# A change to a kernel

A Trainium2 kernel in raw Bass. Each change is traced through the code before it is run; then its result is given, and at the end why.

## The inputs

From the reference program:

~~~python
kernel_name = 'mk_flamingo_gated_d4_seqx_r8_7474b8'
~~~

The reference program's inputs, by name, type and shape:

~~~text
x: float32 [8, 256, 128]
ctx_1024: float32 [8, 256, 128]
g_xattn: float32 [4]
g_ffn: float32 [4]
L0_xattn_W_lin: float32 [256, 128]
L0_xattn_b_lin: float32 [128]
L0_xattn_W_gate: float32 [256, 128]
L0_xattn_b_gate: float32 [128]
L0_ffn_weight: float32 [128, 128]
L0_ffn_bias: float32 [128]
L0_ffn_lora_A: float32 [8, 8, 128]
L0_ffn_lora_B: float32 [8, 128, 8]
L0_ffn_gate_w: float32 [8, 128]
L0_ffn_gate_b: float32 [8]
L1_ffn_Wg: float32 [8, 128]
L1_ffn_W1: float32 [8, 128, 512]
L1_ffn_b1: float32 [8, 512]
L1_ffn_W2: float32 [8, 512, 128]
L1_ffn_b2: float32 [8, 128]
L2_xattn_ln_l_w: float32 [128]
L2_xattn_ln_l_b: float32 [128]
L2_xattn_ln_c_w: float32 [128]
L2_xattn_ln_c_b: float32 [128]
L2_xattn_Wq: float32 [128, 1024]
L2_xattn_Wkv: float32 [128, 2048]
L2_xattn_Wo: float32 [1024, 128]
L2_xattn_bo: float32 [128]
L2_ffn_w_gate: float32 [352, 128]
L2_ffn_w_up: float32 [352, 128]
L2_ffn_w_down: float32 [128, 352]
L3_xattn_Wq: float32 [128, 128]
L3_xattn_bq: float32 [128]
L3_xattn_Wk: float32 [128, 128]
L3_xattn_bk: float32 [128]
L3_xattn_Wv: float32 [128, 128]
L3_xattn_bv: float32 [128]
L3_ffn_router: float32 [128, 8]
L3_ffn_experts_gate: float32 [8, 128, 64]
L3_ffn_experts_up: float32 [8, 128, 64]
L3_ffn_experts_down: float32 [8, 64, 128]
L3_ffn_shared_gate: float32 [128, 128]
L3_ffn_shared_up: float32 [128, 128]
L3_ffn_shared_down: float32 [128, 128]
~~~

## The kernel

This version passes the check below. Parts that the changes do not touch are left out, as marked.

~~~python
import concourse.bass as bass
from concourse import mybir
from contextlib import ExitStack
def flamingo_gated_kernel(nc, A, out):
    from math import exp
    f32, f16, i32, u32 = mybir.dt.float32, mybir.dt.float16, mybir.dt.int32, mybir.dt.uint32
    ALU, ACT, AX = mybir.AluOpType, mybir.ActivationFunctionType, mybir.AxisListType
    P = D = 128
    B, T = A["x"].shape[0], A["x"].shape[1]
    QT = T // P
    TT = QT
    W = TT * P
    NC = B
    S = 3
    IT = (NC - 2) // S
    E = A["L1_ffn_W1"].shape[0]
    I1 = A["L1_ffn_W1"].shape[2]
    M1 = I1 // P
    R = A["L0_ffn_lora_A"].shape[1]
    HD = 64
    INNER = A["L2_xattn_Wq"].shape[1]
    H2 = INNER // HD
    NJ = H2 // 2
# ... lines 24 to 28 left out
    FB = 16
    ctx = ExitStack()
    with ctx:
        def sb(name, shape, dt):
            return ctx.enter_context(nc.sbuf_tensor(name, shape, dt))
        def sem(name):
            return ctx.enter_context(nc.semaphore(name))
# ... lines 36 to 42 left out
        Wh, Wl = sb("weights_hi", [P, cols], f16), sb("weights_lo", [P, cols], f16)
        def wh(name):
            return Wh[:, at[name][0]:at[name][0] + at[name][1]]
        def wl(name):
            return Wl[:, at[name][0]:at[name][0] + at[name][1]]
# ... lines 48 to 51 left out
        BIAS = sb("bias_rows", [P, bcols], f16)
        def bias(name, lo=0, n=None):
            o = bat[name][0] + lo
            return BIAS[:, o:o + (n or bat[name][1])]
        ONES = sb("ones", [P, P], f16)
        IDENT = sb("identity", [P, P], f32)
        IOTA = sb("iota", [P, E], f32)
        DECAY = sb("decay", [P, T], f32)
        EMAX, EMIN = exp(11.0), exp(-11.0)
        MHALF = sb("minus_half", [P, TT], f32)
        PHALF = sb("plus_half", [P, TT], f32)
        GATE = sb("tanh_gates", [P, 2, 4], f32)
        NV = 6 + E * M1
        VEC = sb("vector_columns", [P, NV], f32)
        XIN = [sb(f"x_in{s}", [P, W], f32) for s in range(S)]
        CTX = [sb(f"ctx{s}", [P, W], f32) for s in range(S)]
# ... lines 68 to 71 left out
        WTh = [sb(f"wT_hi{s}", [P, W], f16) for s in range(S)]
        WTl = [sb(f"wT_lo{s}", [P, W], f16) for s in range(S)]
# ... lines 74 to 79 left out
        STAT = [sb(f"stat{s}", [P, TT, 6], f32) for s in range(S)]
        MV = [sb(f"mean_var{s}", [P, TT, 2], f32) for s in range(S)]
        VE = [sb(f"var_eps{s}", [P, TT], f32) for s in range(S)]
        RSTD = [sb(f"rstd{s}", [P, TT], f32) for s in range(S)]
        LG = [sb(f"logits{s}", [P, TT, E], f32) for s in range(S)]
        MX = [sb(f"top{s}", [P, TT, 8], f32) for s in range(S)]
        IX = [sb(f"top_at{s}", [P, TT, 8], u32) for s in range(S)]
        OH = [sb(f"one_hot{s}", [P, 2, TT, E], f32) for s in range(S)]
        RS = [sb(f"router_small{s}", [P, 8, TT], f32) for s in range(S)]
        G = [sb(f"gates{s}", [P, TT, E], f32) for s in range(S)]
        SM = [sb(f"softmax_small{s}", [P, 8, TT], f32) for s in range(S)]
        QB = W // FB
        AREA_WORDS = cols
        AREA = sb("area", [P, AREA_WORDS], f32)
# ... lines 94 to 109 left out
        STAGE = AREA[:, 0:cols]
        NQ = 2 * K2 * D + I2
        LEAK, EXPA = (sb(n, [P, QT, T], f32)[:, :, :] for n in ("leaky", "exp0"))
        EAh, EAl = (sb(n, [P, QT, T], f16)[:, :, :] for n in ("exp0_hi", "exp0_lo"))
        U1 = E * M1 // 2
        NH = 6
        HF, Hh, Hl = area([NH, 2 * W], f32), area([NH, 2 * W], f16), area([NH, 2 * W], f16)
        top[0] = 0
        NK = 3
# ... lines 119 to 121 left out
        NE, NP = 3 * QT, 3 * QT
        EF = area([NE, 2 * T], f32)
        Ph, Pl = area([NP, 2 * T], f16), area([NP, 2 * T], f16)
        OF = area([2, TT, P], f32)
        OTh, OTl = area([NJ, W], f16), area([NJ, W], f16)
        RC = area([2, 2 * QT], f32)
# ... lines 128 to 131 left out
        FH, FM = area([TT, I2], f32), area([TT, I2], f32)
        FHTh, FHTl = area([K2, W], f16), area([K2, W], f16)
        FA, FS = area([TT, I2 // FB], f32), area([TT, I2 // FB], f32)
        top[0] = late
        AT, AF = area([TT, N3], f32), area([TT, N3], f32)
        A3h, A3l = area([K3, W], f16), area([K3, W], f16)
        BANK = [ctx.enter_context(nc.psum_tensor(f"bank{b}", [P, 512], f32)) for b in range(8)]
        FP4 = 10
        ROUTE_A, ROUTE_B = ("a", "a1", "a2", "a3"), ("b", "b1", "b2", "b3", "b4", "b5")
        def route(n):
            return [(n, k) for k in ROUTE_A + ROUTE_B]
        def ln(n, split=True):
            return [(n, "stat"), (n, "apply")] + [(n, "split")] * split
        EARLY = [("ctx", "a"), ("ctx", "b")] + ln("ln_c") + ln("ln_0a") + [
            ("att0", "score"), ("att0", "norm"), ("att0", "exp"), ("att0", "mix"), ("att0", "turn"), ("gates0", "a"), ("gates0", "b")] \
            + ln("ln_0f") + route("logit0") + [("lora0",), ("base0",)] + ln("ln_1a", False) + [("hadamard1",)] \
            + ln("ln_1f") + route("logit1")
        EXPERTS = [("h", 0), ("h", 1), ("h", 2)]
# ... lines 150 to 152 left out
        HEADS = ln("ln_2a", False) + ln("ln_2b")
        HEADS = [t for n, l in enumerate(HEADS) for t in ([l, ("v", n)] if n < 2 * TT else [l])] + [("kq", 0), ("kq", 1)]
# ... lines 155 to 157 left out
        LATE = ln("ln_2f", False) + [("quant2", k) for k in range(FP4)] + [("quant2", "turn")] + [("gateup2", n) for n in range(TT)] \
            + [("quanth", k) for k in range(FP4)] + [("hT", k) for k in range(K2)] + [("down2",)] + ln("ln_3a") + [
            ("k3",), ("q3",), ("v3",), ("att3", "score"), ("att3", "exp"), ("att3", "turn"), ("out3",)] + ln("ln_3f") + route("logit3") + [("ff3", n) for n in range(TT)] + [("aT", k) for k in range(K3)] + [("down3",)]
        SPLITS = {"ctxT", "ln_c", "ln_0a", "ln_0f", "ln_1f", "ln_2b", "ln_3a", "ln_3f", "wT", "lora0", "v", "kq", "oT",
# ... lines 162 to 185 left out
        def lows(step):
            n, k = step[0], step[-1]
            if n == "w":
                return [("kq", k + 2)] * (k + 2 < NJ) + [("oT", k - 5)] * (0 <= k - 5 < NJ)
            if step == ("gates0", "a"):
                return [("wT",)]
            if step == ("att0", "turn") or n == "kq" and k > 1:
                return []
            return [t for t in tiles(step) if t[0] in SPLITS]
        class Count:
            def __init__(self, per_iteration=0, more=0):
                self.per_iteration, self.more = per_iteration, more
            def __mul__(self, n):
                return Count(self.per_iteration * n, self.more * n)
            def __add__(self, n):
                return Count(self.per_iteration, self.more + n)
        class Registers:
            def __init__(self, eng, i, stood=None):
                self.eng, self.i, self.base, self.used, self.stood = eng, i, {}, 0, stood
                self.ring = [eng.alloc_register(name=f"count{k}") for k in range(16)]
            def __call__(self, n):
                if n.per_iteration not in self.base:
                    r = self.base[n.per_iteration] = self.eng.alloc_register(name=f"base{n.per_iteration}")
                    self.eng.reg_mul(r, self.i, n.per_iteration)
                r = self.ring[self.used % 16]
                self.used += 1
                self.eng.reg_add(r, self.base[n.per_iteration], n.more)
                return r
        number = {}
        def no(eng, n):
            return n if isinstance(n, int) else number[eng](n)
        def stand(eng):
            if eng in number:
                eng.sem_inc(number[eng].stood, 1)
        SHARE = 1.0
        ENGINES = ("tensor", "scalar", "vector", "gpsimd")
# ... lines 222 to 234 left out
        def alike(steps):
            return {e: list(steps) for e in ENGINES}
        def merge(heavy, *chains):
            room = [0]
            for name, _ in heavy:
                room.append(room[-1] + (SHARE if name[0] in ("h", "o") else 1))
            out = {}
            starts = []
            for chain in chains:
                at_, t = [], 0
                for name, c in chain:
                    at_.append(t)
                    t += timing(name)[4]
                starts.append([next(n for n in range(len(heavy)) if room[n + 1] * t > x * room[-1]) for x in at_])
            for n, e in enumerate(ENGINES):
                placed = []
                for m, (chain, start) in enumerate(zip(chains, starts)):
                    latest = 0
                    for k, (step, x) in enumerate(zip(chain, start)):
                        latest = min(len(heavy) - 1, max(latest, x + timing(step[0])[n]))
                        turn = placed[-1][1] + 1 if placed and placed[-1][0] == latest and placed[-1][2] == m else 0
                        placed.append((latest, turn, m, step))
                placed.sort(key=lambda v: v[:3])
                out[e] = []
                for x, h in enumerate(heavy):
                    out[e] += [h] + [v[3] for v in placed if v[0] == x]
            return out
        def then(*orders):
            return {e: [step for o in orders for step in o[e]] for e in ENGINES}
        def steps(names, c):
            return [(n, c) for n in names]
        def slot(c, late=True, early=True):
            return merge(steps(EXPERTS + HEADS, c), *[steps(LATE, c - 1)] * late, *[steps(EARLY, c + 1)] * early)
        HEAVY = {"h", "o", "v", "kq", "s", "av", "oT", "proj2", "ln_2b", "set", "vec"}
        HB = 5
        class Part:
# ... lines 271 to 279 left out
                def number_of(kind, t, s):
                    self.total[kind] += 1
                    self.order[kind, t, s] = self.total[kind]
# ... lines 283 to 299 left out
            def count(self, n0, n, k):
                return Count(n, n0 + k) if self.looped else n0 + k
            def tile_no(self, t, s):
                b, k = self.slot[t, s]
                return self.count(self.n0[b], self.n[b], k)
            def high_no(self, t, s):
                return self.count(self.first["high"], self.total["high"], self.order["high", t, s])
            def low_no(self, t, s):
                return self.count(self.first["low"], self.total["low"], self.order["low", t, s])
            def norm_no(self, name, s):
                return self.count(self.first["norm"], self.total["norm"], self.order["norm", name, s])
            def apply_no(self, name, s):
                return self.count(self.first["apply"], self.total["apply"], self.order["apply", name, s])
            def done_no(self):
                return self.count(self.first["part"], 1, 0)
        ROW_W = ["L0g", "L0b", "lora", "L1g"]
        QUANT_W = ["gate2", "up2", "down2"]
        GROUPS = [("L0x",), ("L1a", "L1b"), ("L2q", "L2kv", "L2o"), ("L3q", "L3k", "L3v", "L3r", "L3gate", "L3up", "L3d")]
        PIECES = []
        for g, names in enumerate(GROUPS):
            a, z = at[names[0]][0], at[names[-1]][0] + at[names[-1]][1]
            while a < z:
                n = min(1024, z - a)
                PIECES.append((g, a, n))
                a += n
        pieces = lambda *gs: [("piece", k) for k, p in enumerate(PIECES) if p[0] in gs]
        opening = [("set", n) for n in ROW_W] + [("vec", 0)] + pieces(0)
        start = then(alike(steps(opening, 0)), merge(steps(EARLY, 0), steps(pieces(1), 0)),
                     merge(steps(EXPERTS, 0), steps(EARLY, 1), steps(pieces(2), 0)),
                     merge(steps(HEADS, 0), steps(pieces(3) + [("fp4", k) for k in range(FP4)] + [("set", n) for n in QUANT_W], 0)))
        first = Part(start)
# ... lines 331 to 333 left out
            def __init__(self, part, c):
                self.s, self.n = c % S, Count(S, c) if part.looped else c
        def run(eng, e, step, stood=None):
            for name, c in first.steps[e]:
                step(first, name, Chunk(first, c))
            with eng.Fori(0, IT) as i:
                number[eng] = Registers(eng, i, stood)
                for name, c in main.steps[e]:
                    step(main, name, Chunk(main, c))
            del number[eng]
            for name, c in last.steps[e]:
                step(last, name, Chunk(last, c))
        group_loaded = [sem(f"weights_loaded{g}") for g in range(len(GROUPS))]
        rows_loaded = sem("rows_loaded")
        x_loaded, ctx_loaded, stored = ([sem(f"{n}{s}") for s in range(S)] for n in ("x_loaded", "ctx_loaded", "x_stored"))
        filled = [sem(f"bank_filled{b}") for b in range(8)]
        split_hi = sem("split_high_ready")
        split_lo = sem("split_low_ready")
        EV = {n: sem(n) for n in (
# ... lines 353 to 355 left out
            "exp0", "exp0_high", "exp0_split", "weighted", "gate_tanhs", "diff0", "diff1", "diff3", "two0", "two1", "two3",
            "lora_scaled", "moe_input", "h_ready", "h_high", "h_low", "p_exp", "p_clipped", "p_high", "p_low", "heads_out",
            "x_quant", "tanh2", "h2_quant", "score_max", "p3_ready", "tanh3", "act3", "pads",
            "rec_copied", "expert_added", "base0_used", "proj2_used", "down2_used", "out3_used", "g2_used", "u2_used", "g3_used",
            "u3_used", "logit1_used", "logit3_used")}
        part_done = sem("part_done")
        pool_stood, pe_stood, dve_stood = sem("pool_stood"), sem("tensor_stood"), sem("vector_stood")
        pool_setup = sem("pool_setup")
        dve_step = sem("vector_step")
        def nth(c, n=1, k=0):
            return c.n * n + (k + 1)
        def nth2(c):
            return Count(16, 16 * (c.n.more // S) + 16) if isinstance(c.n, Count) else 16 * (c.n // S) + 16
        def until_filled(eng, p, t, c):
            b = p.slot[t, c.s][0]
            eng.wait_ge(filled[b], no(eng, p.tile_no(t, c.s)))
            return BANK[b]
        def used(p, t, c):
            n, k = t[0], t[1] if len(t) > 1 else 0
            if n in SPLITS:
                return split_lo, p.low_no(t, c.s)
            if n in ("h", "s", "av", "o"):
                of = {"h": U1, "s": NJ * QT, "av": NJ, "o": E}[n]
                return EV[{"h": "h_ready", "s": "p_exp", "av": "heads_out", "o": "expert_added"}[n]], \
                    nth(c, of, k * QT + t[2] if n == "s" else k)
            if n in ("g2", "u2", "g3", "u3", "sh3"):
                return EV[{"sh3": "act3"}.get(n, n + "_used")], nth(c, TT, k)
            return EV[{"vec": "vec_ready", "recT": "rec_copied", "score0": "leaky_ready", "mix0": "weighted", "gates0": "gate_tanhs",
                       "logit0": "lora_scaled", "s3": "p3_ready", "down3": "x_final"}.get(n, n + "_used")], nth(c)
        def until_drained(eng, p, t, c):
            before = p.before[t, c.s]
            if before:
                signal, n = used(p, before[0], Chunk(p, before[1]))
                eng.wait_ge(signal, no(eng, n))
            elif p is not first:
                eng.wait_ge(part_done, no(eng, p.done_no()))
            return BANK[p.slot[t, c.s][0]]
        def bank(p, t, c):
            return BANK[p.slot[t, c.s][0]]
# ... lines 395 to 399 left out
        def st(name, a=0, n=None):
            o = at[name][0] + a
            return STAGE[:, o:o + (n if n is not None else at[name][1])]
        ROWS_WORDS = 4 * D + D + bcols + NQ + 2 * (NQ // FB)
        ROW_AREA = sb("row_area", [P, ROWS_WORDS], f32)
        wcol = [0]
        def work(rows, n):
            wcol[0] += n
            assert wcol[0] <= ROWS_WORDS
            return ROW_AREA[0:rows, wcol[0] - n:wcol[0]]
        ROWS = work(P, 4 * D)
        VROW = work(NV, D)
        BROW = work(1, bcols)
        QROWS = work(P, NQ)
        QMAX, QSCALE = work(P, NQ // FB), work(P, NQ // FB)
        QMAG = AREA[:, at["L2d"][0] + at["L2d"][1] - NQ:at["L2d"][0] + at["L2d"][1]]
        weight_loads = [[] for _ in GROUPS]
        def wload(dst, src):
            weight_loads[wload.group].append((dst, src))
# ... lines 419 to 443 left out
        row_loads = [
            (ROWS[0:E * R, 0:D], A["L0_ffn_lora_A"].rearrange("e r d -> (e r) d")),
            (ROWS[E * R:E * R + E, 0:D], A["L0_ffn_gate_w"]),
            (ROWS[:, D:2 * D], A["L0_ffn_weight"]),
            (ROWS[:, 2 * D:2 * D + E * R].rearrange("p (e r) -> p e r", e=E), A["L0_ffn_lora_B"].rearrange("e o r -> o e r")),
            (ROWS[0:E, 3 * D:4 * D], A["L1_ffn_Wg"])]
# ... lines 450 to 452 left out
        def brow(name, a, n):
            return BROW[0:1, bat[name][0] + a:bat[name][0] + a + n]
# ... lines 455 to 468 left out
        def _(sp):
            def load(c, s):
                sp.wait_ge(EV["x_in_read"], c + 1)
                sp.dma_start(tok(XIN[s]), x_v[:, bass.ds(c * TT, TT), :]).then_inc(x_loaded[s], 16)
                sp.wait_ge(EV["ctx_read"], c + 1)
                sp.dma_start(tok(CTX[s]), c_v[:, bass.ds(c * TT, TT), :]).then_inc(ctx_loaded[s], 16)
            def store(c, s):
                sp.wait_ge(EV["x_final"], c + 1)
                sp.dma_start(o_v[:, bass.ds(c * TT, TT), :], tok(X[s])).then_inc(stored[s], 16)
# ... lines 478 to 480 left out
            for dst, src in row_loads:
                sp.dma_start(dst, src).then_inc(rows_loaded, 16)
            for g, group in enumerate(weight_loads):
                for dst, src in group:
# ... lines 485 to 492 left out
            for s in range(S):
                sp.wait_ge(stored[s], 16 * (1 + len(range(s, NC, S))))
        DPARTS = [(slice(0, P), slice(0, full * D)), (slice(0, I2 - full * P), slice(full * D, K2 * D))]
        ER = E * R
        CS = N3 - 512
# ... lines 498 to 500 left out
        def _(pool):
            zeros = EV["zeros"]
            nc.gpsimd.memset(QROWS[:, 0:2 * K2 * D], 0.0).then_inc(zeros, 1)
            nc.gpsimd.memset(BROW[:, :], 0.0).then_inc(zeros, 1)
            nc.gpsimd.memset(IDENT[:, :], 0.0).then_inc(pool_setup, 1)
            pool.wait_ge(pool_setup, 1)
            nc.gpsimd.affine_select(out=IDENT[:, :], in_=IDENT[:, :], compare_op=ALU.not_equal, fill=1.0, base=0,
                                    pattern=[[-1, P]], channel_multiplier=1)
# ... lines 509 to 516 left out
            i.then_inc(EV["constants"], 1)
            nc.gpsimd.memset(BIAS[:, :], 0.0).then_inc(zeros, 1)
            nc.gpsimd.memset(V1h[:, :, :, HD:HD + 1], 1.0).then_inc(EV["pads"], 1)
            for n, (g, q) in enumerate((g, q) for g in range(2) for q in (QMh, QMl)):
                pool.wait_ge(EV["pads"], n + 1)
                nc.gpsimd.memset(q[(1 - g) * HD:(2 - g) * HD, :, g * T:(g + 1) * T], 0.0).then_inc(EV["pads"], 1)
            def step(p, name, c):
                s, n, k = c.s, name[0], name[-1]
                if n.startswith("ln_") and k == "stat":
                    pool.wait_ge(EV["var_ready"], no(pool, p.norm_no(n, s)))
                    nc.gpsimd.tensor_tensor(RSTD[s][:, :], VE[s][:, :], MHALF[:, :], ALU.pow).then_inc(EV["rstd_ready"], 1)
                if name == ("att0", "norm"):
                    pool.wait_ge(EV["norm_var"], no(pool, nth(c)))
                    nc.gpsimd.tensor_tensor(SM[s][:, 1, :], SM[s][:, 0, :], PHALF[:, :], ALU.pow).then_inc(EV["norm_root"], 1)
                if n == "h":
                    pool.wait_ge(EV["h_ready"], no(pool, nth(c, U1, k)))
                    stand(pool)
                    nc.gpsimd.tensor_scalar(Hh[:, k % NH, :], HF[:, k % NH, :], 1.0, 0.0, ALU.mult, ALU.add)\
                        .then_inc(EV["h_high"], 1)
                    pool.wait_ge(EV["h_high"], no(pool, nth(c, U1, k)))
                    stand(pool)
                    nc.gpsimd.tensor_tensor(Hl[:, k % NH, :], HF[:, k % NH, :], Hh[:, k % NH, :], ALU.subtract)\
                        .then_inc(EV["h_low"], 1)
                if n == "w" and k < NJ:
                    for u in range(k * QT, (k + 1) * QT):
                        pool.wait_ge(EV["p_clipped"], no(pool, nth(c, NJ * QT, u)))
                        stand(pool)
                        nc.gpsimd.tensor_scalar(Ph[:, u % NP, :], EF[:, u % NE, :], 1.0, 0.0, ALU.mult, ALU.add)\
                            .then_inc(EV["p_high"], 1)
                        pool.wait_ge(EV["p_high"], no(pool, nth(c, NJ * QT, u)))
                        stand(pool)
                        nc.gpsimd.tensor_tensor(Pl[:, u % NP, :], EF[:, u % NE, :], Ph[:, u % NP, :], ALU.subtract)\
                            .then_inc(EV["p_low"], 1)
            run(pool, "gpsimd", step, pool_stood)
        @block.scalar
        def _(act):
            def high(p, t, c, dst, rows=slice(0, P), scale=1.0, src=None, last=True, bias=None):
                b = until_filled(act, p, t, c)
                i = nc.scalar.activation(dst, b[rows, 0:W] if src is None else src(b), ACT.Copy if bias is None else ACT.Identity,
                                         scale=scale, **({} if bias is None else {"bias": bias}))
                if last:
                    i.then_inc(split_hi, 1)
            act.wait_ge(rows_loaded, 16 * len(row_loads))
            nc.scalar.activation(GATE[:, :, :], GATE[:, :, :], ACT.Tanh).then_inc(EV["gate_tanh"], 1)
            act.wait_ge(EV["zeros"], 3)
            nc.scalar.copy(BIAS[0:1, :], BROW[0:1, :]).then_inc(EV["bias_high"], 1)
            def step(p, name, c):
                s, n, k = c.s, name[0], name[-1]
                if n == "set":
# ... lines 566 to 576 left out
                if n == "vec":
                    b = until_filled(act, p, name, c)
                    nc.scalar.copy(VEC[:, :], b[:, 0:NV]).then_inc(EV["vec_ready"], 1)
                    act.wait_ge(EV["vec_ready"], 1)
                if n == "piece":
                    g, a, w = PIECES[k]
                    act.wait_ge(group_loaded[g], 16 * len(weight_loads[g]))
                    nc.scalar.copy(Wh[:, a:a + w], STAGE[:, a:a + w]).then_inc(EV["piece_high"], 1)
                if name == ("ctx", "a"):
                    act.wait_ge(EV["constants"], 1)
                    act.wait_ge(ctx_loaded[s], no(act, nth2(c)))
                    nc.scalar.copy(C1h[s][:, :, 0:D], t3(CTX[s])).then_inc(EV["ctx_high"], 1)
                    b = until_filled(act, p, ("ctxT",), c)
                    nc.scalar.activation(TMP[s][:, :], b[:, 0:W], ACT.Square).then_inc(EV["kv_ready"], 1)
                    high(p, ("ctxT",), c, CTh[s][:, :])
                if name == ("ctx", "b"):
                    b = until_filled(act, p, ("recT",), c)
                    nc.scalar.copy(RTOK[s][:, :], b[:, 0:W]).then_inc(EV["rec_copied"], 1)
                if n in ("ln_0a", "ln_0f", "ln_1f", "ln_3a", "ln_3f") and k == "split":
                    high(p, (n,), c, QTh[s][:, :])
# ... lines 597 to 606 left out
                if name == ("att0", "norm"):
                    act.wait_ge(EV["leaky_ready"], no(act, nth(c)))
                    for j in range(QT):
                        i = nc.scalar.activation(EXPA[:, j, :], LEAK[:, j, :], ACT.Square, accum_out=SM[s][:, 2, j:j + 1])
                    i.then_inc(EV["square_ready"], 1)
                if name == ("att0", "exp"):
                    act.wait_ge(EV["norm_scale"], no(act, nth(c)))
                    for j in range(QT):
                        i = nc.scalar.activation(EXPA[:, j, :], LEAK[:, j, :], ACT.Exp, scale=SM[s][:, 3, j:j + 1])
                    i.then_inc(EV["exp0"], 1)
                    act.wait_ge(EV["exp0"], no(act, nth(c)))
                    nc.scalar.copy(EAh, EXPA).then_inc(EV["exp0_high"], 1)
                if name == ("att0", "turn"):
                    high(p, ("wT",), c, WTh[s][:, :])
                if name == ("gates0", "a"):
                    ps = until_filled(act, p, ("gates0",), c)[:, :].rearrange("p (t c d) -> p t c d", t=TT, c=2)
                    nc.scalar.activation(t3(TMP[s]), ps[:, :, 0, :], ACT.Tanh)
                    nc.scalar.activation(t3(TMP2[s]), ps[:, :, 1, :], ACT.Tanh, scale=0.5).then_inc(EV["gate_tanhs"], 1)
                if n.startswith("logit") and k == "a3":
                    act.wait_ge(EV["diff" + n[-1]], no(act, nth(c)))
                    if n == "logit3":
                        nc.scalar.activation(G[s][:, :, :], LG[s][:, :, :], ACT.Exp)
# ... lines 629 to 631 left out
                if n == "h":
                    act.wait_ge(EV["h_low"], no(act, nth(c, U1, k)))
                    b = until_filled(act, p, ("h", k), c)
                    for i in range(2):
                        m = 2 * k + i
                        z = nc.scalar.activation(HF[:, k % NH, i * W:(i + 1) * W], b[:, i * W:(i + 1) * W], ACT.Gelu,
                                                 bias=VEC[:, 6 + m:7 + m], scale=1.0)
                    z.then_inc(EV["h_ready"], 1)
                if n == "v":
                    h = k % 2
                    high(p, name, c, V1h[:, k // 2, h * H2 // 2:(h + 1) * H2 // 2, 0:HD],
                         src=lambda b: b[:, :].rearrange("p (h d) -> p h d", d=HD))
# ... lines 644 to 649 left out
                if n == "s":
                    for i in range(QT):
                        u = k * QT + i
                        act.wait_ge(EV["p_low"], no(act, nth(c, NJ * QT, u)))
                        ps = until_filled(act, p, ("s", k, i), c)
                        nc.scalar.activation(EF[:, u % NE, :], ps[:, :], ACT.Exp).then_inc(EV["p_exp"], 1)
                if n == "w":
                    if 0 <= k - 4 < NJ:
                        high(p, ("oT", k - 4), c, OTh[:, k - 4, :])
                if name == ("quant2", "turn"):
                    high(p, ("quant2",), c, QTh[s][:, :])
                if n == "gateup2":
                    b = until_filled(act, p, ("g2", k), c)
                    nc.scalar.activation(FM[:, k, :], b[:, 0:I2], ACT.Tanh, scale=0.5).then_inc(EV["tanh2"], 1)
                if n == "hT":
                    r = slice(0, min(P, I2 - k * P))
# ... lines 666 to 670 left out
                if name == ("att3", "exp"):
                    act.wait_ge(EV["score_max"], no(act, nth(c)))
                    ps = bank(p, ("s3",), c)
                    for j in range(QT):
# ... lines 675 to 679 left out
                if n == "ff3":
                    b = until_filled(act, p, ("g3", k), c)
                    nc.scalar.activation(AT[:, k, 0:512], b[:, :], ACT.Tanh, scale=0.5).then_inc(EV["tanh3"], 1)
                    b = until_filled(act, p, ("sh3", k), c)
                    nc.scalar.activation(AT[:, k, 512:N3], b[:, 0:CS], ACT.Tanh, scale=0.5).then_inc(EV["tanh3"], 1)
                if n == "aT":
                    high(p, name, c, A3h[:, k, :])
            run(act, "scalar", step)
        @block.vector
        def _(dve):
            V = nc.vector
            count, made = [0], [None]
            def mark(ins, sm=None, value=None):
                if sm is None:
                    count[0] += 1
                    sm, value = dve_step, count[0]
                ins.then_inc(sm, 1)
                made[0] = (sm, value)
            def settle():
                dve.wait_ge(made[0][0], no(dve, made[0][1]))
            def low(p, t, c, dst, hi, src=None, scale=None, done=True, add=None):
                dve.wait_ge(split_hi, no(dve, p.high_no(t, c.s)))
                b = bank(p, t, c)
                v = b[:, 0:W] if src is None else src(b)
                if scale is not None:
                    i = V.scalar_tensor_tensor(dst, v, scale, hi, ALU.mult, ALU.subtract)
                elif add is not None:
                    i = V.scalar_tensor_tensor(dst, v, add, hi, ALU.add, ALU.subtract)
                else:
                    i = V.tensor_tensor(dst, v, hi, ALU.subtract)
                if done:
                    mark(i, split_lo, p.low_no(t, c.s))
            def fp4(src, n, big, amax, scale):
                v = src.rearrange("p (n f) -> p n f", f=FB)
                m = big.rearrange("p (n f) -> p n f", f=FB)
                wide = lambda t: t.unsqueeze(2).broadcast_to([P, n // FB, FB])
                return [lambda: V.tensor_reduce(amax, v, axis=AX.X, op=ALU.max, apply_absolute_value=True),
                        lambda: V.tensor_scalar(scale, amax, 1.0 / 6.0, 1e-12, ALU.mult, ALU.max),
                        lambda: V.reciprocal(amax, scale),
                        lambda: V.tensor_scalar(amax, amax, 1.0 - 2.0 ** -23, None, ALU.mult),
                        lambda: V.tensor_tensor(v, v, wide(amax), ALU.mult),
                        lambda: V.tensor_scalar(big.bitcast(i32), src.bitcast(i32), 0x7F800000, None, ALU.bitwise_and),
                        lambda: V.tensor_scalar(big, big, 1.0, 1.5 * 2.0 ** 22, ALU.max, ALU.mult),
                        lambda: V.tensor_tensor(src, src, big, ALU.add),
                        lambda: V.tensor_tensor(src, src, big, ALU.subtract),
                        lambda: V.tensor_tensor(v, v, wide(scale), ALU.mult)]
# ... lines 726 to 728 left out
            for s in range(S):
                dve.sem_inc(stored[s], 16)
            mark(V.memset(DECAY[:, :], 0.9)); settle()
            dve.wait_ge(EV["bias_high"], 1)
            mark(V.tensor_tensor(BIAS[32:33, :], BROW[0:1, :], BIAS[0:1, :], ALU.subtract)); settle()
            dve.sem_inc(EV["h_low"], NH)
            dve.wait_ge(rows_loaded, 16 * len(row_loads))
            dve.wait_ge(EV["constants"], 1)
            done = {}
            def keep(key):
                done[key] = made[0]
            def need(*keys):
                for v in dict.fromkeys(done[key] for key in keys if key in done):
                    dve.wait_ge(v[0], no(dve, v[1]))
            def route(p, c, n, k, off, stride, factor, full):
                s, t = c.s, (n,)
                need(("route", s))
                if k == "a":
                    b = until_filled(dve, p, t, c)
                    lg = b[:, 0:TT * stride].rearrange("p (t c) -> p t c", c=stride)[:, :, off:off + E]
                    i = V.tensor_copy(LG[s][:, :, :], lg)
                    mark(i) if n == "logit0" else mark(i, EV[n + "_used"], nth(c))
                if k == "a1":
                    stand(dve)
                    for j in range(TT):
                        i = V.max(MX[s][:, j, :], LG[s][:, j, :])
                    mark(i)
                if k == "a2":
                    for j in range(TT):
                        i = V.max_index(IX[s][:, j, :], MX[s][:, j, :], LG[s][:, j, :])
                    mark(i)
                if k == "a3":
                    if full:
                        mark(V.tensor_tensor(LG[s][:, :, :], LG[s][:, :, :], MX[s][:, :, 0:1].broadcast_to([P, TT, E]), ALU.subtract))
                    mark(V.tensor_tensor(RS[s][:, 0, :], MX[s][:, :, 1], MX[s][:, :, 0], ALU.subtract),
                         EV["diff" + n[-1]], nth(c))
                    mark(V.tensor_tensor(OH[s][:, :, :, :], IOTA[:, :].unsqueeze(1).unsqueeze(1).broadcast_to([P, 2, TT, E]),
                                         IX[s][:, :, 0:2].rearrange("p t j -> p j t").unsqueeze(3).broadcast_to([P, 2, TT, E]),
                                         ALU.is_equal))
                if k == "b":
                    dve.wait_ge(EV["two" + n[-1]], no(dve, nth(c)))
                    if full:
                        mark(V.tensor_reduce(RS[s][:, 2, :], G[s][:, :, :], axis=AX.X, op=ALU.add))
                    else:
                        mark(V.tensor_scalar(RS[s][:, 2, :], RS[s][:, 1, :], 1.0, None, ALU.add))
                if k == "b1":
                    mark(V.reciprocal(RS[s][:, 3, :], RS[s][:, 2, :]))
                if k == "b2":
                    mark(V.tensor_scalar(RS[s][:, 3, :], RS[s][:, 3, :], factor, None, ALU.mult))
                if k == "b3":
                    mark(V.tensor_tensor(RS[s][:, 4, :], RS[s][:, 3, :], RS[s][:, 1, :], ALU.mult))
                if k == "b4":
                    mark(V.tensor_tensor(OH[s][:, :, :, :], OH[s][:, :, :, :],
                                         RS[s][:, 3:5, :].unsqueeze(3).broadcast_to([P, 2, TT, E]), ALU.mult))
                if k == "b5":
                    i = V.tensor_tensor(G[s][:, :, :], OH[s][:, 0, :, :], OH[s][:, 1, :, :], ALU.add)
                    mark(i, EV["moe_input"], nth(c)) if n == "logit1" else mark(i)
                keep(("route", s))
            def add_bank(p, t, c, gate):
                need(("X", c.s))
                b, s = until_filled(dve, p, t, c), c.s
                mark(V.scalar_tensor_tensor(X[s][:, :], b[:, 0:W], gate, X[s][:, :], ALU.mult, ALU.add), *used(p, t, c))
                keep(("X", s))
            gx = lambda l: GATE[:, 0, l:l + 1]
            gf = lambda l: GATE[:, 1, l:l + 1]
            def step(p, name, c):
# ... lines 795 to 811 left out
                if n == "vec":
                    dve.wait_ge(EV["vec_ready"], 1)
                    dve.wait_ge(EV["gate_tanh"], 1)
                if n == "piece":
                    g, a, w = PIECES[k]
                    dve.wait_ge(EV["piece_high"], k + 1)
                    mark(V.tensor_tensor(Wl[:, a:a + w], STAGE[:, a:a + w], Wh[:, a:a + w], ALU.subtract), EV["piece_low"], k + 1)
                if n == "fp4":
                    need("rows")
                    i = fp4(QROWS, NQ, QMAG, QMAX, QSCALE)[k]()
# ... lines 822 to 829 left out
                    low(p, ("ctxT",), c, CTl[s][:, :], CTh[s][:, :])
                if n.startswith("ln_"):
                    src, dst = {"ln_c": (CTX[s], TMP[s]), "ln_0a": (XIN[s], Q[s]), "ln_2b": (Q[s], Q[s])}.get(n, (X[s], Q[s]))
                    if k == "stat":
                        need(*{"ln_c": [], "ln_0a": [], "ln_2b": [("Q", s)]}.get(n, [("X", s)]))
                        if n == "ln_0a":
                            dve.wait_ge(x_loaded[s], no(dve, nth2(c)))
# ... lines 837 to 841 left out
                        mark(i); settle()
                        mark(V.tensor_scalar(VE[s][:, :], MV[s][:, :, 1], 1e-5, None, ALU.add), EV["var_ready"], p.norm_no(n, s))
                    if k == "apply":
                        if n == "ln_c":
                            until_filled(dve, p, ("recT",), c)
                        dve.wait_ge(EV["rstd_ready"], no(dve, p.norm_no(n, s)))
                        if n != "ln_c":
                            need(("Q", s))
# ... lines 850 to 882 left out
                    for j in range(TT):
                        i = V.tensor_scalar(TMP[s][:, j * D:(j + 1) * D], v[:, j, 0:D], SM[s][:, 5, j:j + 1], None, ALU.mult)
                    mark(i, EV["weighted"], nth(c))
                if name == ("gates0", "a"):
                    low(p, ("wT",), c, WTl[s][:, :], WTh[s][:, :])
                if name == ("gates0", "b"):
                    dve.wait_ge(EV["gate_tanhs"], no(dve, nth(c)))
                    need(("Q", s))
# ... lines 891 to 935 left out
                def low_kq(j):
                    low(p, ("kq", j), c, KTl[:, j % NK, :], KTh[:, j % NK, :], done=False)
                    for g in range(2):
                        r = slice(g * HD, (g + 1) * HD)
                        low(p, ("kq", j), c, QMl[r, j % NK, g * T:(g + 1) * T], QMh[r, j % NK, g * T:(g + 1) * T],
                            scale=HD ** -0.5, done=g == 1, src=lambda b: b[r, W:2 * W])
# ... lines 942 to 1031 left out
            def begin_iteration():
                dve.sem_clear(dve_step)
                count[0] = 0
                done.clear()
# ... lines 1036 to 1051 left out
        def _(pe):
            mm = nc.tensor.matmul
            def product(o, ah, al, bh, bl, start=True, stop=True):
                mm(o, ah, bh, start=start, stop=False)
                mm(o, al, bh, start=False, stop=False)
                return mm(o, ah, bl, start=False, stop=stop)
            def fill(i, p, t, c):
                i.then_inc(filled[p.slot[t, c.s][0]], 1)
            def transposes(p, t, c, src, rows=P, n=TT):
                b = until_drained(pe, p, t, c)
                if rows < P:
                    stand(pe)
                for j in range(n):
                    i = nc.tensor.transpose(b[0:rows, j * P:(j + 1) * P], src(j), IDENT[:, :])
                fill(i, p, t, c)
            def turn(p, t, c, parts):
                b = until_drained(pe, p, t, c)
                for o, src, rows in parts:
                    i = nc.tensor.transpose(b[0:src.shape[1], o:o + rows], src, IDENT[0:rows, 0:rows])
                fill(i, p, t, c)
            pe.wait_ge(EV["constants"], 1)
            pe.wait_ge(rows_loaded, 16 * len(row_loads))
            def step(p, name, c):
                s, n, k = c.s, name[0], name[-1]
                if n == "set":
                    if k in QUANT_W:
                        pe.wait_ge(EV["rows_quant"], 1)
                    q = lambda i, j: QROWS[0:min(P, I2 - j * P), (i * K2 + j) * D:(i * K2 + j + 1) * D]
                    tall = lambda i: [(j * P, q(i, j), min(P, I2 - j * P)) for j in range(K2)]
# ... lines 1081 to 1096 left out
                if name == ("att0", "score"):
                    pe.wait_ge(split_lo, no(pe, p.low_no(("ln_0a",), s)))
                    ps = until_drained(pe, p, ("score0",), c)
                    for j in range(QT):
# ... lines 1101 to 1111 left out
                    pe.wait_ge(EV["weighted"], no(pe, nth(c)))
                    transposes(p, ("wT",), c, lambda j: col(TMP[s], j))
                if name == ("gates0", "a"):
                    if not p.looped and p is first:
                        pe.wait_ge(EV["piece_low"], len(pieces(0)))
                    pe.wait_ge(split_lo, no(pe, p.low_no(("wT",), s)))
                    w = lambda t, j: t[:, j * 2 * D:(j + 1) * 2 * D]
                    ps = until_drained(pe, p, ("gates0",), c)
                    for j in range(TT):
# ... lines 1121 to 1125 left out
                if n in ("logit0", "logit1", "logit3") and k == "a":
                    pe.wait_ge(split_lo, no(pe, p.low_no(({"logit0": "ln_0f", "logit1": "ln_1f", "logit3": "ln_3f"}[n],), s)))
                    ps = until_drained(pe, p, (n,), c)
                    w = {"logit0": "L0g", "logit1": "L1g", "logit3": "L3r"}[n]
# ... lines 1130 to 1139 left out
                if n == "base0":
                    pe.wait_ge(split_lo, no(pe, p.low_no(("lora0",), s)))
                    ps = until_drained(pe, p, name, c)
                    for j in range(TT):
# ... lines 1144 to 1149 left out
                if n == "h":
                    if k == 0:
                        pe.wait_ge(EV["moe_input"], no(pe, nth(c)))
                        if p is first:
                            pe.wait_ge(EV["piece_low"], len(pieces(0, 1)))
                    ps = until_drained(pe, p, name, c)
                    for j in range(2):
# ... lines 1157 to 1159 left out
                if n == "o" and k < E:
                    pe.wait_ge(EV["h_low"], no(pe, nth(c, U1, k * M1 // 2 + M1 // 2 - 1) + NH))
                    ps = until_drained(pe, p, name, c)
                    for j in range(TT):
# ... lines 1164 to 1291 left out
_INS = ['x', 'ctx_1024', 'g_xattn', 'g_ffn', 'L0_xattn_W_lin', 'L0_xattn_b_lin', 'L0_xattn_W_gate', 'L0_xattn_b_gate',
# ... lines 1293 to 1298 left out
def kernel(**inputs):
# ... lines 1300 to 1305 left out
    for name in _INS:
        a = _np.ascontiguousarray(inputs[name])
        arrays[f"in_{name}_dram"] = a
        args[name] = nc.dram_tensor(f"in_{name}_dram", a.shape, _mybir.dt.from_np(a.dtype), kind="ExternalInput").ap()
    out = nc.dram_tensor("out_0_dram", arrays["in_x_dram"].shape, _mybir.dt.float32, kind="ExternalOutput").ap()
# ... lines 1311 to 1314 left out
~~~

## The check

Each version is built for the chip and then run in the instruction-level simulator with its race detector on. The run must end, and the outputs must be finite and agree with the reference within bounds. A version can fail by a data race, a semaphore race, a deadlock, NaN or inf, wrong values, a read of memory that it has not written, or a refusal by the build. The simulator fills memory that was never written with NaN and refuses most reads of bytes that still belong to an earlier tile.

## Change 1, to the kernel above

~~~diff
--- before.py
+++ after.py
@@ -142,8 +142,9 @@
             return [(n, k) for k in ROUTE_A + ROUTE_B]
         def ln(n, split=True):
             return [(n, "stat"), (n, "apply")] + [(n, "split")] * split
-        EARLY = [("ctx", "a"), ("ctx", "b")] + ln("ln_c") + ln("ln_0a") + [
-            ("att0", "score"), ("att0", "norm"), ("att0", "exp"), ("att0", "mix"), ("att0", "turn"), ("gates0", "a"), ("gates0", "b")] \
+        EARLY = [("ctx", "a"), ("ctx", "b")] + ln("ln_0a") + [
+            ("att0", "score"), ("att0", "norm"), ("att0", "exp"), ("att0", "mix"), ("att0", "turn")] + ln("ln_c") + [
+            ("gates0", "a"), ("gates0", "b")] \
             + ln("ln_0f") + route("logit0") + [("lora0",), ("base0",)] + ln("ln_1a", False) + [("hadamard1",)] \
             + ln("ln_1f") + route("logit1")
         EXPERTS = [("h", 0), ("h", 1), ("h", 2)]
@@ -187,7 +188,7 @@
             n, k = step[0], step[-1]
             if n == "w":
                 return [("kq", k + 2)] * (k + 2 < NJ) + [("oT", k - 5)] * (0 <= k - 5 < NJ)
-            if step == ("gates0", "a"):
+            if step == ("ln_c", "stat"):
                 return [("wT",)]
             if step == ("att0", "turn") or n == "kq" and k > 1:
                 return []
@@ -319,12 +320,13 @@
         for g, names in enumerate(GROUPS):
             a, z = at[names[0]][0], at[names[-1]][0] + at[names[-1]][1]
             while a < z:
-                n = min(1024, z - a)
+                n = min(512, z - a)
                 PIECES.append((g, a, n))
                 a += n
         pieces = lambda *gs: [("piece", k) for k, p in enumerate(PIECES) if p[0] in gs]
         opening = [("set", n) for n in ROW_W] + [("vec", 0)] + pieces(0)
-        start = then(alike(steps(opening, 0)), merge(steps(EARLY, 0), steps(pieces(1), 0)),
+        n = EARLY.index(("ln_c", "stat"))
+        start = then(alike(steps(EARLY[:n] + opening, 0)), merge(steps(EARLY[n:], 0), steps(pieces(1), 0)),
                      merge(steps(EXPERTS, 0), steps(EARLY, 1), steps(pieces(2), 0)),
                      merge(steps(HEADS, 0), steps(pieces(3) + [("fp4", k) for k in range(FP4)] + [("set", n) for n in QUANT_W], 0)))
         first = Part(start)
@@ -356,7 +358,7 @@
             "exp0", "exp0_high", "exp0_split", "weighted", "gate_tanhs", "diff0", "diff1", "diff3", "two0", "two1", "two3",
             "lora_scaled", "moe_input", "h_ready", "h_high", "h_low", "p_exp", "p_clipped", "p_high", "p_low", "heads_out",
             "x_quant", "tanh2", "h2_quant", "score_max", "p3_ready", "tanh3", "act3", "pads",
-            "rec_copied", "expert_added", "base0_used", "proj2_used", "down2_used", "out3_used", "g2_used", "u2_used", "g3_used",
+            "bias_ready", "rec_copied", "expert_added", "base0_used", "proj2_used", "down2_used", "out3_used", "g2_used", "u2_used", "g3_used",
             "u3_used", "logit1_used", "logit3_used")}
         part_done = sem("part_done")
         pool_stood, pe_stood, dve_stood = sem("pool_stood"), sem("tensor_stood"), sem("vector_stood")
@@ -522,6 +524,11 @@
                 nc.gpsimd.memset(q[(1 - g) * HD:(2 - g) * HD, :, g * T:(g + 1) * T], 0.0).then_inc(EV["pads"], 1)
             def step(p, name, c):
                 s, n, k = c.s, name[0], name[-1]
+                if n == "piece":
+                    g, a, w = PIECES[k]
+                    pool.wait_ge(EV["piece_high"], k + 1)
+                    nc.gpsimd.tensor_tensor(Wl[:, a:a + w], STAGE[:, a:a + w], Wh[:, a:a + w], ALU.subtract)\
+                        .then_inc(EV["piece_low"], 1)
                 if n.startswith("ln_") and k == "stat":
                     pool.wait_ge(EV["var_ready"], no(pool, p.norm_no(n, s)))
                     nc.gpsimd.tensor_tensor(RSTD[s][:, :], VE[s][:, :], MHALF[:, :], ALU.pow).then_inc(EV["rstd_ready"], 1)
@@ -529,20 +536,12 @@
                     pool.wait_ge(EV["norm_var"], no(pool, nth(c)))
                     nc.gpsimd.tensor_tensor(SM[s][:, 1, :], SM[s][:, 0, :], PHALF[:, :], ALU.pow).then_inc(EV["norm_root"], 1)
                 if n == "h":
-                    pool.wait_ge(EV["h_ready"], no(pool, nth(c, U1, k)))
-                    stand(pool)
-                    nc.gpsimd.tensor_scalar(Hh[:, k % NH, :], HF[:, k % NH, :], 1.0, 0.0, ALU.mult, ALU.add)\
-                        .then_inc(EV["h_high"], 1)
                     pool.wait_ge(EV["h_high"], no(pool, nth(c, U1, k)))
                     stand(pool)
                     nc.gpsimd.tensor_tensor(Hl[:, k % NH, :], HF[:, k % NH, :], Hh[:, k % NH, :], ALU.subtract)\
                         .then_inc(EV["h_low"], 1)
                 if n == "w" and k < NJ:
                     for u in range(k * QT, (k + 1) * QT):
-                        pool.wait_ge(EV["p_clipped"], no(pool, nth(c, NJ * QT, u)))
-                        stand(pool)
-                        nc.gpsimd.tensor_scalar(Ph[:, u % NP, :], EF[:, u % NE, :], 1.0, 0.0, ALU.mult, ALU.add)\
-                            .then_inc(EV["p_high"], 1)
                         pool.wait_ge(EV["p_high"], no(pool, nth(c, NJ * QT, u)))
                         stand(pool)
                         nc.gpsimd.tensor_tensor(Pl[:, u % NP, :], EF[:, u % NE, :], Ph[:, u % NP, :], ALU.subtract)\
@@ -556,10 +555,6 @@
                                          scale=scale, **({} if bias is None else {"bias": bias}))
                 if last:
                     i.then_inc(split_hi, 1)
-            act.wait_ge(rows_loaded, 16 * len(row_loads))
-            nc.scalar.activation(GATE[:, :, :], GATE[:, :, :], ACT.Tanh).then_inc(EV["gate_tanh"], 1)
-            act.wait_ge(EV["zeros"], 3)
-            nc.scalar.copy(BIAS[0:1, :], BROW[0:1, :]).then_inc(EV["bias_high"], 1)
             def step(p, name, c):
                 s, n, k = c.s, name[0], name[-1]
                 if n == "set":
@@ -577,6 +572,9 @@
                 if n == "vec":
                     b = until_filled(act, p, name, c)
                     nc.scalar.copy(VEC[:, :], b[:, 0:NV]).then_inc(EV["vec_ready"], 1)
+                    nc.scalar.activation(GATE[:, :, :], GATE[:, :, :], ACT.Tanh).then_inc(EV["gate_tanh"], 1)
+                    act.wait_ge(EV["zeros"], 3)
+                    nc.scalar.copy(BIAS[0:1, :], BROW[0:1, :]).then_inc(EV["bias_high"], 1)
                     act.wait_ge(EV["vec_ready"], 1)
                 if n == "piece":
                     g, a, w = PIECES[k]
@@ -637,6 +635,8 @@
                         z = nc.scalar.activation(HF[:, k % NH, i * W:(i + 1) * W], b[:, i * W:(i + 1) * W], ACT.Gelu,
                                                  bias=VEC[:, 6 + m:7 + m], scale=1.0)
                     z.then_inc(EV["h_ready"], 1)
+                    act.wait_ge(EV["h_ready"], no(act, nth(c, U1, k)))
+                    nc.scalar.copy(Hh[:, k % NH, :], HF[:, k % NH, :]).then_inc(EV["h_high"], 1)
                 if n == "v":
                     h = k % 2
                     high(p, name, c, V1h[:, k // 2, h * H2 // 2:(h + 1) * H2 // 2, 0:HD],
@@ -654,6 +654,10 @@
                         ps = until_filled(act, p, ("s", k, i), c)
                         nc.scalar.activation(EF[:, u % NE, :], ps[:, :], ACT.Exp).then_inc(EV["p_exp"], 1)
                 if n == "w":
+                    if k < NJ:
+                        for u in range(k * QT, (k + 1) * QT):
+                            act.wait_ge(EV["p_clipped"], no(act, nth(c, NJ * QT, u)))
+                            nc.scalar.copy(Ph[:, u % NP, :], EF[:, u % NE, :]).then_inc(EV["p_high"], 1)
                     if 0 <= k - 4 < NJ:
                         high(p, ("oT", k - 4), c, OTh[:, k - 4, :])
                 if name == ("quant2", "turn"):
@@ -729,10 +733,7 @@
             for s in range(S):
                 dve.sem_inc(stored[s], 16)
             mark(V.memset(DECAY[:, :], 0.9)); settle()
-            dve.wait_ge(EV["bias_high"], 1)
-            mark(V.tensor_tensor(BIAS[32:33, :], BROW[0:1, :], BIAS[0:1, :], ALU.subtract)); settle()
             dve.sem_inc(EV["h_low"], NH)
-            dve.wait_ge(rows_loaded, 16 * len(row_loads))
             dve.wait_ge(EV["constants"], 1)
             done = {}
             def keep(key):
@@ -812,10 +813,8 @@
                 if n == "vec":
                     dve.wait_ge(EV["vec_ready"], 1)
                     dve.wait_ge(EV["gate_tanh"], 1)
-                if n == "piece":
-                    g, a, w = PIECES[k]
-                    dve.wait_ge(EV["piece_high"], k + 1)
-                    mark(V.tensor_tensor(Wl[:, a:a + w], STAGE[:, a:a + w], Wh[:, a:a + w], ALU.subtract), EV["piece_low"], k + 1)
+                    dve.wait_ge(EV["bias_high"], 1)
+                    mark(V.tensor_tensor(BIAS[32:33, :], BROW[0:1, :], BIAS[0:1, :], ALU.subtract), EV["bias_ready"], 1); settle()
                 if n == "fp4":
                     need("rows")
                     i = fp4(QROWS, NQ, QMAG, QMAX, QSCALE)[k]()
@@ -830,6 +829,8 @@
                     low(p, ("ctxT",), c, CTl[s][:, :], CTh[s][:, :])
                 if n.startswith("ln_"):
                     src, dst = {"ln_c": (CTX[s], TMP[s]), "ln_0a": (XIN[s], Q[s]), "ln_2b": (Q[s], Q[s])}.get(n, (X[s], Q[s]))
+                    if name == ("ln_c", "stat"):
+                        low(p, ("wT",), c, WTl[s][:, :], WTh[s][:, :])
                     if k == "stat":
                         need(*{"ln_c": [], "ln_0a": [], "ln_2b": [("Q", s)]}.get(n, [("X", s)]))
                         if n == "ln_0a":
@@ -842,8 +843,8 @@
                         mark(i); settle()
                         mark(V.tensor_scalar(VE[s][:, :], MV[s][:, :, 1], 1e-5, None, ALU.add), EV["var_ready"], p.norm_no(n, s))
                     if k == "apply":
-                        if n == "ln_c":
-                            until_filled(dve, p, ("recT",), c)
+                        if n in ("ln_c", "ln_0a"):
+                            until_filled(dve, p, ("wT",) if n == "ln_c" else ("recT",), c)
                         dve.wait_ge(EV["rstd_ready"], no(dve, p.norm_no(n, s)))
                         if n != "ln_c":
                             need(("Q", s))
@@ -883,8 +884,6 @@
                     for j in range(TT):
                         i = V.tensor_scalar(TMP[s][:, j * D:(j + 1) * D], v[:, j, 0:D], SM[s][:, 5, j:j + 1], None, ALU.mult)
                     mark(i, EV["weighted"], nth(c))
-                if name == ("gates0", "a"):
-                    low(p, ("wT",), c, WTl[s][:, :], WTh[s][:, :])
                 if name == ("gates0", "b"):
                     dve.wait_ge(EV["gate_tanhs"], no(dve, nth(c)))
                     need(("Q", s))
@@ -1070,10 +1069,10 @@
                     i = nc.tensor.transpose(b[0:src.shape[1], o:o + rows], src, IDENT[0:rows, 0:rows])
                 fill(i, p, t, c)
             pe.wait_ge(EV["constants"], 1)
-            pe.wait_ge(rows_loaded, 16 * len(row_loads))
             def step(p, name, c):
                 s, n, k = c.s, name[0], name[-1]
                 if n == "set":
+                    pe.wait_ge(rows_loaded, 16 * len(row_loads))
                     if k in QUANT_W:
                         pe.wait_ge(EV["rows_quant"], 1)
                     q = lambda i, j: QROWS[0:min(P, I2 - j * P), (i * K2 + j) * D:(i * K2 + j + 1) * D]
@@ -1112,8 +1111,9 @@
                     pe.wait_ge(EV["weighted"], no(pe, nth(c)))
                     transposes(p, ("wT",), c, lambda j: col(TMP[s], j))
                 if name == ("gates0", "a"):
-                    if not p.looped and p is first:
+                    if p is first:
                         pe.wait_ge(EV["piece_low"], len(pieces(0)))
+                        pe.wait_ge(EV["bias_ready"], 1)
                     pe.wait_ge(split_lo, no(pe, p.low_no(("wT",), s)))
                     w = lambda t, j: t[:, j * 2 * D:(j + 1) * 2 * D]
                     ps = until_drained(pe, p, ("gates0",), c)
~~~

### Trace

1. The hunks in order.
- EARLY: `ln_c` moves from before `ln_0a` to after `("att0","turn")`.
- `lows`: the `wT` low split is attributed to `("ln_c","stat")` instead of `("gates0","a")`.
- PIECES: 512 columns instead of 1024.
- `start`: EARLY up to `ln_c` runs for chunk 0 ahead of `opening`; the rest merges with `pieces(1)`.
- New semaphore `bias_ready`.
- Pool: gains the `piece` low subtract (STAGE, Wh, Wl) and loses the Hh and Ph copies.
- Scalar: gains Hh and Ph copies; GATE tanh and the BIAS copy move into `vec`.
- Vector: BIAS row 32 moves to `vec`; the piece subtract goes; the `wT` low moves to `ln_c` stat; the `until_filled` before apply changes.
- Tensor: the `rows_loaded` wait moves into `set`; `gates0` waits `bias_ready`.

2. GATE on scalar. The removed line `act.wait_ge(rows_loaded, 16 * len(row_loads))` preceded the tanh. In the new place `until_filled(act, p, name, c)` for `("vec",0)` comes first. That bank is filled by a tensor transpose of VROW, and `set` steps on the tensor queue run before it, each with `pe.wait_ge(rows_loaded, 16 * len(row_loads))`. In `opening` the sets of ROW_W precede `vec`, so the vec fill follows the full count. GATE loads are presumably in the left-out lines of `row_loads`. Scalar therefore learns of the loads through PE's fill. The same transitivity serves BROW, whose memset is covered by `zeros` 3.

3. Is `zeros` 3 still sound? Three increments by Pool, for QROWS, BROW and BIAS; Pool's prologue has no wait on scalar. It closes. But BROW's row loads write after the memset: the sync queue's waits are in lines left out and unchanged.

4. BIAS on vector: `dve.wait_ge(EV["bias_high"], 1)`, then the subtract marked `bias_ready`. Vector's own removed `rows_loaded` wait is replaced by `bias_high`, which scalar issues after the fill. Reader of BIAS: `gates0` now waits `bias_ready` in `first`. Are there earlier bias users on PE? EARLY before `ln_c` holds ctx, ln_0a and att0. The ctx transposes use IDENT; recT is a transpose. The score product uses Q and context splits; its printed part shows no bias. The later ones (such as `logit0` and `base0`) follow `gates0` on PE's queue. It closes on the printed lines.

5. Does anything in EARLY[:n] need weights? ctx a/b, ln_0a, att0 score..turn: the first weight use is `gates0`, for L0x, as `piece_low` of `pieces(0)` is awaited there. ln_0a uses no VEC column on the printed lines; DECAY and IOTA are built in prologues. VEC holds 6 + E*M1 columns, the first six possibly layer norm vectors. Vector's `vec` step waits `vec_ready` and `gate_tanh` with a plain dve wait, consistent with GATE and VEC being needed after; the ln_0a apply is in left-out lines. ln_0a in the reordered part runs before `vec`, and its split on scalar is `high(p, (n,), c, QTh[s])` with no bias or scale printed. Vector's `low` for it is left out.

6. Does AREA or STAGE overlap buffers that early steps write? STAGE is AREA[:, 0:cols]; LEAK, EXPA, EAh and EAl are own `sb` tensors, TMP, RTOK and C1h too as far as named. att0 already ran while pieces(1) staged in the old start. It closes.

7. Piece numbering. Scalar increments `piece_high` per piece in order k; Pool waits k+1 and increments `piece_low`. Each engine's pieces appear in index order: opening, pieces(1), (2), (3) in successive merges. Scalar and Pool share the same k. The piece columns of Wl now have one writer, Pool. GpSimd reading f32 STAGE and f16 Wh in SBUF is legal. Vector's `mark(..., EV["piece_low"], k+1)` is gone, so counts remain single-source. Would Vector have relied on its own pieces? QMAG overlies AREA's L2d region; `fp4` writes QMAG on Vector. Staging in AREA is read by Scalar and by Pool now. What stops Vector's fp4 step from overwriting QMAG before Pool read the piece? QMAG is `AREA[:, at["L2d"]...-NQ : ...]`. L2d is in no GROUP list, so no piece reads L2d's own columns; but QMAG is `NQ` columns wide and begins before them, over columns that pieces(2) read, and these are covered by the PE wait for `v` on `pieces(0, 1, 2)`. QUANT_W sets write L2 quantised weights directly, so no stage is read there. It likely closes.

8. Other AREA reuse: HF, Hh, EF and so on occupy AREA words where STAGE sits. In the first part EXPERTS run while pieces(2) stage. HF writes by scalar need staging of the overlapped words done on Pool too. Previously Vector did Wl and Pool did Hh. The first `h` on PE waits `piece_low >= len(pieces(0, 1))` before filling, scalar waits that fill, so HF, written after, follows those low subtracts. For later areas, the left-out lines include a wait of the PE for `v` on `pieces(0, 1, 2)`; its count uses `len(pieces(...))` of `piece_low` and remains valid with the new writer. Vector's writes to FH and AF in AREA happen in LATE, after `main` starts; the waits that put them behind Pool's reads are not traced here. Likely closed.

9. Deadlock on h: scalar issues gelu, awaits its own `h_ready`, copies Hh, increments `h_high`; Pool subtracts, increments `h_low`. Scalar's `h_low` wait covers slot reuse: for h k it waits nth(c,U1,k) = k+1, with NH=6 pre-increments, so Hl from k-6 is done, meaning HF free. Hh k%NH: readers are PE `o` matmuls and Pool's subtract.

10. Who protected Hh from overwriting before PE read it? Old Pool waited only `h_ready`; scalar's wait on `filled` of `("h",k)` follows PE's queue, where the `o` of six tiles back was issued earlier. PE matmuls complete in order by the Trainium skill's tensor engine page, so the fill implies those reads done. Scalar does it directly now; it closes.

11. Ph: scalar waits `p_clipped`, copies, increments `p_high`. Ph u%NP readers are `av` on PE and Pool's subtract. Scalar wrote EF for u after `until_filled(("s",...))`, so the same cover exists. Order on scalar: `s` k and `w` k; `s` waits `p_low` nth(u) with pre-increments (unseen), NE = 3*QT, hence `w` k-3 on Pool. Scalar's `w` k-3 must come before `s` k on its queue: HEADS has w trailing s by a short lag in lines left out. Vector clipping depends on `p_exp` only. If w k lags s k by less than three, no cycle; the old Pool order had the same `w` lag, but scalar now must itself reach `w` k-3 first. Its `w` already serves `oT` k-4, and PE's `av` lies between. No cycle shows.

12. The `wT` move. PE fills `wT` at turn; scalar `high` at turn; Vector `low` at `ln_c` stat, waiting `high_no`. `lows` matches, and it is emitted before the stat. ln_c apply writes TMP[s], which PE reads in the `wT` transpose: `until_filled(dve, p, ("wT",), c)` guards. TMP's square from ctx a (`kv_ready`) and `weighted` are earlier Vector work; write-after-write on Vector against `weighted` is covered by PE's wait on it. ln_0a apply took the `recT` wait, for Q.

13. Who reads TMP after ln_c? `gates0 a` scalar writes tanh to TMP after `gates0` fill; PE's gates0 uses ln_c's transposed split? The ln_c split reads TMP on PE before gates0. CTX release: `ctx_read` moves with the steps that own it. Norm counts follow `order["norm",...]` built from the step lists; Pool's stat order matches.

14. Forecast: the moved accesses each have a wait. Riskiest is ln_c's apply over TMP, closed by the `wT` fill; the left-out lines on VEC and the ctx release stay as residual risk. The version is expected to pass.

Verdict before the run: it passes the check (chance of passing: 66 in 100).

### Result

The version failed with a data race.

~~~text
RaceCondition: Single-core race (core 0)
WRITE(temp2_0) without proper synchronization with prior op READ(temp2_0) which is DVE instruction #36, but this WRITE is only synchronized with DVE instructions through #35.
Prior Instruction I-3324 : DVE TensorTensor wait:S[split_high_ready]>=8 out=[dt.float16@normed_ctxT_lo0_set:[[256, 128], [1, 256]]] in=[dt.float32@temp2_0_set:[[256, 128], [1, 256]], dt.float16@normed_ctxT_hi0_set:[[256, 128], [1, 256]]] op=AluOpType.subtract  update:S[split_low_ready]++1
Current Instruction I-991 : ACT Activation out=[dt.float32@temp2_0_set:[[256, 128], [1, 256]]] in=[dt.float32@bank6_set+128:[[512, 128], [256, 2], [1, 128]], 0, 0.5, 0] func=ActivationFunctionType.Tanh  update:S[gate_tanhs]++1
~~~

## Trying a fix

The prior read is DVE's low subtract for `ln_c`, I-3324 (DVE #36): it takes `temp2_0` and the high half and writes `normed_ctxT_lo0`. ACT's I-991 is the second `Tanh` of `("gates0", "a")`, writing `TMP2[s]`. ACT waits only for the `gates0` fill, before which PE waits `split_lo` for `("wT",)`. That count used to follow the `ln_c` low. The change puts the `wT` low at `("ln_c", "stat")`, ahead of `("ln_c", "split")`, so the fill proves DVE only through #35. If the left-out `gates0` products read `normed_ctxT_lo0`, as is likely, they lost their cover too. PE must wait for the later `ln_c` count. An ACT wait would protect `TMP2` alone; waiting on PE would also cover such a read by the products, if there is one, and keeps the moved split.

~~~diff
--- before.py
+++ after.py
@@ -1115,5 +1115,5 @@
                         pe.wait_ge(EV["piece_low"], len(pieces(0)))
                         pe.wait_ge(EV["bias_ready"], 1)
-                    pe.wait_ge(split_lo, no(pe, p.low_no(("wT",), s)))
+                    pe.wait_ge(split_lo, no(pe, p.low_no(("ln_c",), s)))
                     w = lambda t, j: t[:, j * 2 * D:(j + 1) * 2 * D]
                     ps = until_drained(pe, p, ("gates0",), c)
~~~

DVE emits the `wT` low before the `ln_c` low of the same chunk, so the later `split_lo` count covers both, and the `gates0` fill carries it to ACT's `Tanh`. The `ln_c` split precedes `gates0` in every engine's chain, so no cycle is expected. The tile key `("ln_c",)` is inferred from `SPLITS` and its siblings. Other reuse of `TMP`, `TMP2` or the staging area in left-out lines may still hide a second race. Chance of passing: 77 in 100.

The patched version passed the check.

The run confirms the wait on the `ln_c` count and shows no second fault; the patched version was not run on a chip. It is a cure: one wait names a later count, and the hunks of the change stay. Given up is `gates0` starting on PE before the `ln_c` low ends. That the `gates0` products read `normed_ctxT_lo0` was a guess at left-out lines, which the run does not settle.

## Why change 1 failed

The deciding rule, that every earlier read must be ordered before an overwrite, comes from the message. Before the change the `ln_c` low had the smaller `split_lo` number, so the `wT` wait on PE covered both lows, and scalar's wait for the `gates0` fill carried that cover to the tanh. A chip is exposed too: the Trainium skill's architecture overview says engines run in parallel and unsynchronised access to the same memory is a real hazard.

The trace in hindsight. Step 13 went wrong. It followed the scalar tanh into `TMP` and passed over the next line, `nc.scalar.activation(t3(TMP2[s]), ps[:, :, 1, :], ACT.Tanh, scale=0.5)`. It also asked whether `gates0` uses the `ln_c` split and left the question unanswered.

For the `split_lo` numbers, step 12 checked only that `lows` and the issue point of the `wT` low agree. It did not ask whether a wait on `wT` still implied everything it had implied before. Step 12 also called the square from `("ctx", "a")` Vector work, which is false: `nc.scalar.activation(TMP[s][:, :], b[:, 0:W], ACT.Square)` is on scalar. That slip did not cause this failure.

The printed code gave the check: `"ln_c"` is in `SPLITS`, and the new `EARLY` with the new `lows` numbers the `wT` low at `("ln_c","stat")`, ahead of the `ln_c` split. Only one `split_lo` wait of `gates0` is printed, and it names the smaller number. That the `ln_c` low might still be running when `gates0` was filled was therefore to be suspected, though a left-out line could have held another wait. That this low reads `TMP2[s]` is in left-out lines, and only the message shows it. Step 14's "the moved accesses each have a wait" rested on these two steps.

To carry over. When a change moves an increment of a shared, ordered counter earlier, recheck each wait that names it: list the increments that the wait used to cover and no longer does, and ask whether any read or write that they signalled must still come before an access that follows the wait, on that engine or on one that it signals in turn.
